# A change to a kernel

A Trainium2 kernel in raw Bass. Each change is traced through the code before it is run; then its result is given, and at the end why.

## The inputs

The reference program's inputs, by name, type and shape:

~~~text
x: float32 [4, 256, 256]
ctx_1024: float32 [4, 256, 128]
pos_1xS: int32 [1, 256]
mask_BxS_ik0: int32 [4, 256]
mask_BxS2_bk0: bool [4, 256]
L0_xattn_W_mem: float32 [256, 128]
L0_xattn_W_gate: float32 [256, 512]
L0_xattn_b_gate: float32 [256]
L0_xattn_norm_w: float32 [256]
L1_xattn_ln_in_w: float32 [256]
L1_xattn_ln_post_attn_w: float32 [256]
L1_xattn_ln_post_cross_w: float32 [256]
L1_xattn_v_qkv: float32 [256, 768]
L1_xattn_l_qkv: float32 [256, 768]
L1_xattn_v_dense: float32 [256, 256]
L1_xattn_l_dense: float32 [256, 256]
L1_xattn_cq_w: float32 [256, 128]
L1_xattn_ckv_w: float32 [128, 256]
L1_xattn_cdense_w: float32 [128, 256]
L1_xattn_v_gate: float32 [256, 688]
L1_xattn_v_up: float32 [256, 688]
L1_xattn_v_down: float32 [688, 256]
L1_xattn_l_gate: float32 [256, 688]
L1_xattn_l_up: float32 [256, 688]
L1_xattn_l_down: float32 [688, 256]
L2_xattn_ln_q_g: float32 [256]
L2_xattn_ln_q_b: float32 [256]
L2_xattn_Wq: float32 [256, 1024]
L2_xattn_Wkv: float32 [128, 2048]
L2_xattn_Wo: float32 [1024, 256]
L2_xattn_attn_gate: float32 [1]
L2_xattn_ln_ff_g: float32 [256]
L2_xattn_ln_ff_b: float32 [256]
L2_xattn_W1: float32 [256, 1024]
L2_xattn_W2: float32 [1024, 256]
L2_xattn_ff_gate: float32 [1]
L3_xattn_W_mem: float32 [256, 128]
L3_xattn_W_gate: float32 [256, 512]
L3_xattn_b_gate: float32 [256]
L3_xattn_norm_w: float32 [256]
~~~

## The kernel

This version passes the check below. Parts that the changes do not touch are left out, as marked.

~~~python
from contextlib import ExitStack
from itertools import chain
import numpy as np
import concourse.bass as bass
from concourse import mybir
F32 = mybir.dt.float32
F32R = mybir.dt.float32r
BF16 = mybir.dt.bfloat16
I32 = mybir.dt.int32
U8 = mybir.dt.uint8
ALU = mybir.AluOpType
ACT = mybir.ActivationFunctionType
AX = mybir.AxisListType
P = 128
BATCH, S, D = 4, 256, 256
C = 128
LANES = 2
PAIRS = BATCH // LANES
DC = D // P
ST = S // P
# ... lines 21 to 34 left out
V_PAD = 56
VROW = V_PAD + HEADS * P
def columns(*sizes):
    at = [0]
    for s in sizes:
# ... lines 40 to 45 stand in the diff
(M_VDOWN, M_LDOWN, M_DOWN_END) = columns(IC * D, (IC - 1) * D)
(Q_WQ, Q_WKV, Q_END) = columns(DC * INNER, 2 * INNER)
(F_WO, F_W1, F_W2, F_END) = columns(NC2 * D, DC * INNER, NC2 * D)
VECTORS = ["L0_xattn_b_gate", "L0_xattn_norm_w", "L1_xattn_ln_in_w", "L1_xattn_ln_post_cross_w",
           "L1_xattn_ln_post_attn_w", "L2_xattn_ln_q_g", "L2_xattn_ln_q_b", "L2_xattn_ln_ff_g",
# ... lines 51 to 54 left out
(K_IDENT, K_ONES, K_ROT, K_OWN16, K_OWN8, K_SEL, K_HALF, K_IOTA, K_EPS, K_END) = columns(
# ... lines 56 to 59 left out
(T_COS, T_SIN, T_PLACE, T_END) = columns(ST * P, ST * P, 4 * PLACE_COLS)
(KB_IDENT, KB_CAUSAL, KB_CAUSAL_T, KB_SEL, KB_ONEROW, KB_END) = columns(P, P, P, 8, P)
class Signal:
    def __init__(self, sem, per_pass):
        self.sem, self.per_pass = sem, per_pass
    def at(self, it, k):
        return self.sem, it * self.per_pass + k
class Steps:
    def __init__(self, engine, raised, it):
        self.engine, self.raised, self.it, self.n = engine, raised, it, 0
    def done(self, instruction):
        self.n += 1
        instruction.then_inc(self.raised.sem, 1)
        self.engine.wait_ge(*self.raised.at(self.it, self.n))
# ... lines 74 to 78 left out
PLAN = {
    ("self", 0): {"rotate": 0, "split": 2, "stack": 4, "max": 6, "heads": 2, "turn": 14, "end": 15},
    ("early", 1): {"rotate": 0, "split": 3, "stack": 5, "end": 7},
    ("self", 1): {"max": 0, "heads": 1, "turn": 16, "end": 17},
    ("cross", 0): {"dense": 2, "norm": 4, "project": 6, "stack": 7, "max": 9, "heads": 3, "turn": 15, "end": 17},
    ("cross", 1): {"dense": 2, "norm": 4, "project": 6, "stack": 7, "max": 9, "heads": 3, "turn": 15, "end": 17},
# ... lines 85 to 93 left out
def heads_at(plan, step, heads):
    if step < plan.get("max", plan["end"]):
        return []
    n = plan["heads"]
    return range(n * (step - plan["max"]), min(heads, n * (step - plan["max"] + 1)))
# ... lines 99 to 105 stand in the diff
            return stack.enter_context(nc.sbuf_tensor(name, [P, cols], dt))
        def signal(name, per_pass=1):
            return Signal(stack.enter_context(nc.semaphore(name)), per_pass)
        gm_w = sb("gm_w", GM_END)
        attn_w = sb("attn_w", A_END)
# ... lines 111 to 117 left out
        tanh_gates = sb("tanh_gates", 2)
        weights_in = {n: signal(f"weights_in_{n}") for n in ("gm", "l1a", "l1m", "l1d", "l2q", "l2f")}
        const_in = signal("const_in")
        onehot_ready = signal("onehot_ready")
        trig_done = signal("trig_done")
# ... lines 123 to 128 stand in the diff
            def __init__(self, t):
                self.t = t
                def s(name, per_pass=1):
                    return signal(f"{name}_{'AB'[t]}", per_pass)
                def m(name, cols, dt=F32):
                    return sb(f"{name}_{'AB'[t]}", cols, dt)
                self.ps = stack.enter_context(nc.psum_tensor(f"ps_{'AB'[t]}", [P, 4, 512], F32))
                self.x = m("x", DC * S)
                self.ctx = m("ctx", S)
# ... lines 138 to 140 left out
                self.v = m("v", ST * VROW)
                self.xin = self.v[:, 0:DC * S]
                self.expert_i = self.v[:, DC * S:DC * S + S].bitcast(I32)
                self.big = m("big", NC2 * S)
                self.big2 = m("big2", NC2 * S)
                self.probs = m("probs", 2 * 512)
                self.xn = m("xn", DC * S)
                self.xv = m("xv", DC * S)
                self.xl = m("xl", DC * S)
# ... lines 150 to 153 left out
                self.keep_col = m("keep_col", ST, U8)
                self.keep_row = m("keep_row", S, U8)
                self.key_bias = m("key_bias", ST)
                self.mask_row = m("mask_row", S, BF16)
                self.max = m("max", ST * HEADS)
                self.max_parts = m("max_parts", ST * 32, BF16)
                self.max_rows = m("max_rows", S, BF16)
                self.stat = m("stat", 8)
                self.inputs_in = s("inputs_in")
                self.masks_in = s("masks_in")
                self.out_in_dram = s("out_in_dram", 16)
                self.v_cleared = s("v_cleared", 2)
# ... lines 166 to 173 stand in the diff
                self.gm_probs = s("gm_probs", 2)
# ... lines 175 to 181 stand in the diff
                self.sq_ready = s("sq_ready", 7)
                self.sumsq_done = s("sumsq_done", 7)
                self.rstd_ready = s("rstd_ready", 7)
                self.normed = s("normed", 7)
# ... lines 186 to 221 left out
                self.added_done = s("added_done", 5)
# ... lines 223 to 233 left out
            def chunk(self, tile, c, lo=0, hi=S):
                return tile[:, c * S + lo:c * S + hi]
            def half(self, bank, h, lo=0, hi=S):
                return self.ps[:, bank, h * S + lo:h * S + hi]
            def values(self, a, h, kt):
                at = kt * VROW + V_PAD + h * P - HEAD_DIM[a] * (h % GROUP[a])
                return self.v[:, at:at + P]
            def slots(self, kt, lo, width):
# ... lines 242 to 247 stand in the diff
            return tile[:, at + chunk * width + lo:at + chunk * width + hi]
        def up_unit(m):
            n = 8 if m < IC - 1 else 4
            return ffn_w[:, 0:M_END].rearrange("p (n i) -> p n i", i=I_PAD)[:, 0:n, m * P:(m + 1) * P]
# ... lines 252 to 264 left out
        block = stack.enter_context(nc.Block())
        @block.sync
        def _(sp):
            for L in lanes:
                sp.sem_inc(L.out_in_dram.sem, 16)
            sp.dma_start(const[:], const_d).then_inc(const_in.sem, 16)
            sp.dma_start(pos_i[:], pos_d.rearrange("a s -> (a s)").partition_broadcast(P))\
                .then_inc(const_in.sem, 16)
            sp.dma_start(lanes[1].big[:, 0:T_END], trig_d).then_inc(const_in.sem, 16)
            sp.dma_start(gm_w[:], gm_d[0]).then_inc(weights_in["gm"].sem, 16)
            with sp.Fori(0, PAIRS) as it:
                for L in lanes:
                    n = it * LANES + L.t
                    sp.dma_start(L.ctx[:], ctx_d[bass.ds(n, 1)].rearrange("a p n -> (a p) n"))\
# ... lines 279 to 284 stand in the diff
                                 expert_d[bass.ds(n, 1)].rearrange("a s -> (a s)").partition_broadcast(P))\
                        .then_inc(L.masks_in.sem, 16)
                    sp.dma_start(L.keep_col[:], keep_col_d[bass.ds(n, 1)].bitcast(U8).rearrange("a (p n) -> (a p) n", p=P))\
                        .then_inc(L.masks_in.sem, 16)
                    sp.dma_start(L.keep_row[0:1, :], keep_row_d[bass.ds(n, 1)].bitcast(U8)).then_inc(L.masks_in.sem, 16)
                sp.dma_start(attn_w[:], l1a_d).then_inc(weights_in["l1a"].sem, 16)
                sp.dma_start(ffn_w[:], l1m_d).then_inc(weights_in["l1m"].sem, 16)
                for L in lanes:
                    sp.wait_ge(*L.gate_done.at(it, 1))
                sp.dma_start(gm_w[:], gm_d[1]).then_inc(weights_in["gm"].sem, 16)
                sp.wait_ge(*lanes[1].pv_done.at(it, 2 * HEADS))
                sp.dma_start(down_w[:, 0:M_DOWN_END], l1d_d).then_inc(weights_in["l1d"].sem, 16)
                for L in lanes:
                    sp.wait_ge(*L.added_done.at(it, 2))
                sp.dma_start(attn_w[:, 0:Q_END], l2q_d).then_inc(weights_in["l2q"].sem, 16)
# ... lines 300 to 305 stand in the diff
            sp.wait_ge(weights_in["gm"].sem, 16 + PAIRS * 32)
            for L in lanes:
                sp.wait_ge(L.out_in_dram.sem, 16 + PAIRS * 16)
        @block.gpsimd
        def _(pool):
            def wait(sem, value):
                pool.wait_ge(sem, value)
                pool.sem_inc(pool_waits.sem, 1)
            with pool.Fori(0, PAIRS) as it:
                for L in lanes:
                    nc.gpsimd.memset(L.max_rows[:], 0.0)
                    nc.gpsimd.memset(L.mask_row[:], 0.0).then_inc(L.rows_cleared.sem, 1)
                for L in lanes:
# ... lines 319 to 321 left out
                    for kt in range(ST):
                        last = nc.gpsimd.memset(L.slots(kt, 64, HEAD_DIM[SELF]), 1.0)
                    last.then_inc(L.v_cleared.sem, 1)
                def resize_for_cross(L):
                    wait(*L.pv_done.at(it, HEADS))
                    for kt in range(ST):
# ... lines 328 to 330 left out
                def resize_for_latent(L):
                    wait(*L.pv_done.at(it, 2 * HEADS))
                    if L.t == 1:
                        for M in lanes:
                            wait(*M.added_done.at(it, 3))
                    for kt in range(ST):
                        last = nc.gpsimd.memset(L.slots(kt, 64, HEAD_DIM[LATENT]), 1.0)
                    last.then_inc(L.v_resized.sem, 1)
                def stacked_keys(L, a):
                    n = 0 if a == SELF else 4
                    own = K_OWN16 if a == SELF else K_OWN8
                    for h in range(HEADS):
# ... lines 343 to 348 left out
                        nc.gpsimd.tensor_scalar(L.chunk(L.kz, h), L.chunk(L.big, t), const[:, mask:mask + 1],
                                                const[:, maxima:maxima + 1], ALU.mult, ALU.add)\
                            .then_inc(L.key_ready.sem, 1)
                def latent_keys_lo(L, half):
                    wait(*L.scores_t.at(it, 2 * HEADS + 8 * half))
                    for h in range(8):
                        if h % 4 == 0:
                            wait(*L.k2_lo.at(it, 2 * half + h // 4 + 1))
                        nc.gpsimd.tensor_scalar(L.chunk(L.kz, 8 + h), L.chunk(L.big, 4 + h // 2),
                                                const[:, K_HALF + h % 2:K_HALF + h % 2 + 1], None, ALU.mult)\
# ... lines 359 to 361 left out
                for L in lanes:
# ... lines 363 to 370 left out
                for L in lanes:
                    wait(*L.pv_done.at(it, 3 * HEADS))
        @block.tensor
        def _(pe):
            mm = nc.tensor.matmul
            pe.wait_ge(const_in.sem, 80)
            pe.wait_ge(onehot_ready.sem, 1)
            for half, table in enumerate((T_COS, T_SIN)):
                for c in range(ST):
                    last = mm(lanes[0].half(0, half), lanes[1].big[:, table + c * P:table + (c + 1) * P],
                              lanes[0].chunk(lanes[0].big, c), start=(c == 0), stop=(c == ST - 1))
# ... lines 382 to 439 stand in the diff
                        .then_inc(L.sumsq_done.sem, 1)
                def layer_norm_sum(L, n):
                    pe.wait_ge(*L.added.at(it, 3 + n))
                    pe.wait_ge(*L.v_saved.at(it, 6))
                    for c in range(DC):
                        last = mm(L.half(3, 0), ones, L.chunk(L.x, c), start=(c == 0), stop=(c == DC - 1))
                    last.then_inc(L.sum_done.sem, 1)
                def product(out, weights, n, width, lo, L):
                    terms = [(i, a, b) for i in range(4) for a, b in ((0, 0), (0, 1), (1, 0))]
                    for t, (i, a, b) in enumerate(terms):
                        at = (n + i) * width + lo
                        last = mm(out, weights(a)[:, at:at + P], L.x_part(i, b), start=(t == 0),
                                  stop=(t == len(terms) - 1))
                    return last
                def self_qkv(L):
                    if L.t == 0:
                        pe.wait_ge(weights_in["l1a"].sem, it * 16 + 16)
                    pe.wait_ge(*L.split_v.at(it, 1))
                    parts = [(A_VQKV, L.xv, c) for c in range(DC)] + [(A_LQKV, L.xl, c) for c in range(DC)]
                    for m in range(4):
                        for i, (at, src, c) in enumerate(parts):
                            if m == 0 and i == DC:
                                pe.wait_ge(*L.split.at(it, 1))
                            last = mm(L.half(m // 2, m % 2), w(attn_w, at, c, m * P, (m + 1) * P, 3 * D),
                                      L.chunk(src, c), start=(i == 0), stop=(i == 3))
# ... lines 465 to 467 left out
                    for kt in range(ST):
                        for i, (at, src, c) in enumerate(parts):
                            last = mm(L.half(3, kt), L.chunk(src, c, kt * P, (kt + 1) * P),
                                      w(attn_w, at, c, 2 * D, 3 * D, 3 * D), start=(i == 0), stop=(i == 3))
                        if kt == ST - 1:
# ... lines 473 to 479 left out
                def stack_queries_and_keys(L, a):
# ... lines 481 to 486 left out
                    chunks = tiles // 4
# ... lines 488 to 589 left out
                def self_dense(L):
# ... lines 591 to 600 left out
                    last.then_inc(L.added_done.sem, 1)
# ... lines 602 to 612 left out
                def cross_dense(L):
# ... lines 614 to 617 left out
                    last.then_inc(L.added_done.sem, 1)
# ... lines 619 to 631 left out
                def experts_down(L):
                    if L.t == 0:
                        pe.wait_ge(weights_in["l1d"].sem, it * 16 + 16)
                    for m in range(DC):
                        i = 0
                        for k in range(IC):
# ... lines 638 to 643 left out
                            if m == DC - 1 and k == IC - 1:
                                last.then_inc(L.added_done.sem, 1)
                            yield
                def latent_v(L):
                    if L.t == 0:
                        pe.wait_ge(weights_in["l2q"].sem, it * 16 + 16)
# ... lines 650 to 676 left out
                def latent_dense(L):
                    if L.t == 0:
                        pe.wait_ge(weights_in["l2f"].sem, it * 16 + 16)
                    pe.wait_ge(*L.head_out.at(it, GROUP_BASE[LATENT] + HEADS))
                    for m in range(DC):
                        for k in range(NC2):
                            last = mm(L.half(0, m), w(ffn_w, F_WO, k, m * P, (m + 1) * P, D),
                                      L.chunk(L.big2, k), start=(k == 0), stop=(k == NC2 - 1))
                    last.then_inc(L.added_done.sem, 1)
                def ffn_up(L):
                    pe.wait_ge(*L.x_lo.at(it, 2))
                    for m in range(NC2):
# ... lines 689 to 692 left out
                        for t, (c, a, b) in enumerate(terms):
                            last = mm(L.half(m // 2, m % 2), L.unit(u, a)[:, c * 512 + at:c * 512 + at + P],
# ... lines 695 to 698 left out
                def ffn_down(L):
                    for m in range(DC):
                        for k in range(NC2):
                            if m == 0 and k % 2 == 0:
                                pe.wait_ge(*L.gelu_ready.at(it, k // 2 + 1))
                            last = mm(L.half(0, m), w(ffn_w, F_W2, k, m * P, (m + 1) * P, D),
                                      L.chunk(L.big, k), start=(k == 0), stop=(k == NC2 - 1))
                            if m == DC - 1 and k == NC2 - 1:
                                last.then_inc(L.added_done.sem, 1)
                            if k % 4 == 3:
                                yield
                def each(stage, *args):
# ... lines 711 to 721 stand in the diff
                    for step in range(plan["end"]):
                        if step == plan.get("rotate"):
                            rotate_halves(L)
                        if step == plan.get("stack"):
# ... lines 726 to 731 left out
                def to_cross(L):
                    plan = PLAN["cross", L.t]
                    for step in range(plan["end"]):
# ... lines 735 to 740 left out
                        if step == plan["stack"]:
# ... lines 742 to 793 left out
                each(sum_squares, 0)
# ... lines 795 to 810 left out
                each(sum_squares, 6)
        @block.scalar
        def _(act):
            fn = nc.scalar.activation
# ... lines 815 to 817 left out
            fn(tanh_gates[:], vec[:, VEC_GATES:VEC_GATES + 2], ACT.Tanh).then_inc(tanh_ready.sem, 1)
            act.wait_ge(trig_done.sem, 1)
            fn(cos[:], lanes[0].half(0, 0), ACT.Copy)
            fn(place[:], lanes[1].big[:, T_PLACE:T_END], ACT.Copy)
            fn(sin[:], lanes[0].half(0, 1), ACT.Copy).then_inc(trig_ready.sem, 1)
            with act.Fori(0, PAIRS) as it:
                step = Steps(act, act_step, it)
# ... lines 825 to 843 stand in the diff
                    for c in range(DC):
                        last = fn(L.chunk(L.xl, c), L.half(1, c), ACT.Sigmoid, bias=vec[:, bg + c:bg + c + 1])
                    last.then_inc(L.gate_saved.sem, 1)
                def rstd(L, n):
# ... lines 848 to 851 left out
                    step.done(fn(L.rstd[:], L.half(2, 0), ACT.Ln, bias=eps, scale=1.0 / D))
                    fn(L.rstd[:], L.rstd[:], ACT.Exp, scale=-0.5).then_inc(L.rstd_ready.sem, 1)
                def x_hi(L):
                    act.wait_ge(*L.split.at(it, 3))
                    fn(L.q[:, 0:512], L.xv[:], ACT.Copy)
                    fn(L.q[:, 512:1024], L.xl[:], ACT.Copy).then_inc(L.x_hi.sem, 1)
                def xn_hi(L):
                    act.wait_ge(*L.normed.at(it, 6))
                    fn(L.q[:, 0:512], L.xn[:], ACT.Copy).then_inc(L.x_hi.sem, 1)
                def w1_hi(L, u):
                    act.wait_ge(weights_in["l2f"].sem, it * 16 + 16)
                    act.wait_ge(*L.scores_t.at(it, 3 * HEADS))
                    fn(L.unit(IC + u, 0).rearrange("p (n i) -> p n i", i=512), w1_unit(u), ACT.Copy)\
                        .then_inc(L.w_hi.sem, 1)
                def up_hi(L, m):
                    act.wait_ge(weights_in["l1m"].sem, it * 16 + 16)
# ... lines 868 to 870 left out
                    fn(L.unit(m, 0)[:, 0:n * P].rearrange("p (n i) -> p n i", i=P), up_unit(m), ACT.Copy)\
                        .then_inc(L.w_hi.sem, 1)
                def qk_save(L):
                    for j in range(2):
                        yield
                        act.wait_ge(*L.qk_done.at(it, j + 1))
                        fn(L.big[:, j * 512:(j + 1) * 512], L.ps[:, j, :], ACT.Copy)\
# ... lines 878 to 881 left out
                def self_hi(L):
                    act.wait_ge(*L.rotated.at(it, 1))
                    fn(L.parts[:, 0:1024], L.big[:, 1024:2048], ACT.Copy).then_inc(L.hi_ready.sem, 1)
                def cross_hi(L):
                    act.wait_ge(*L.cross_done.at(it, 1))
                    act.wait_ge(*L.scores_t.at(it, HEADS))
                    fn(L.parts[:, 0:512], L.ps[:, 0, :], ACT.Copy).then_inc(L.hi_ready.sem, 1)
# ... lines 889 to 925 left out
                def max_save(L, block):
# ... lines 927 to 929 left out
                    if a == LATENT:
                        act.wait_ge(*L.rows_cleared.at(it, 1))
                        fn(L.max_rows[0:32, :], turned, ACT.Copy).then_inc(L.max_saved.sem, 2)
# ... lines 933 to 937 left out
                def probabilities(L, block):
                    a, h0, heads = BLOCKS[block]
                    def exps(h):
# ... lines 941 to 945 left out
                        if a == LATENT:
                            for kt in range(ST):
                                last = fn(dst[:, (1 - kt) * S:(2 - kt) * S], L.half(h % 2, 1 - kt), ACT.Exp,
                                          bias=L.key_bias[:, kt:kt + 1], scale=SCALE[a])
                        else:
                            lo = P if a == SELF else 0
                            last = fn(dst[:, lo:512], L.ps[:, h % 2, lo:512], ACT.Exp, scale=SCALE[a])
                        last.then_inc(L.probs_ready.sem, 1)
                    def reciprocals(g):
# ... lines 955 to 958 left out
                        step.done(fn(r, L.ps[64:P, 2 + g % 2, 0:S], ACT.Ln))
                        fn(r, r, ACT.Exp, scale=-1.0).then_inc(L.recip_ready.sem, 1)
# ... lines 961 to 966 left out
                def silu(L):
                    for m in range(IC):
# ... lines 969 to 975 left out
                        fn(L.probs[0:rows, (m % 2) * 512:(m % 2) * 512 + S], L.half(m % 4, 0)[0:rows],
                           ACT.Silu).then_inc(L.silu_ready.sem, 1)
                        yield
                def gelu(L):
                    for j in range(4):
                        act.wait_ge(*L.w1_done.at(it, j + 1))
                        fn(L.big[:, j * 512:(j + 1) * 512], L.ps[:, j, :], ACT.Gelu)\
                            .then_inc(L.gelu_ready.sem, 1)
                        yield
                def each(stage, *args):
# ... lines 986 to 994 stand in the diff
                def to_self(L, name="self"):
                    plan = PLAN[name, L.t]
                    for step in range(plan["end"]):
                        if step == plan.get("split"):
                            self_hi(L)
                        if step == plan.get("stack"):
# ... lines 1001 to 1005 left out
                def to_cross(L):
                    plan = PLAN["cross", L.t]
                    for step in range(plan["end"]):
# ... lines 1009 to 1012 left out
                        if step == plan["stack"]:
# ... lines 1014 to 1091 left out
        def _(dve):
            tt = nc.vector.tensor_tensor
# ... lines 1094 to 1096 left out
            for c in range(ST):
                last = ts(lanes[0].chunk(lanes[0].big, c), pos_i[:], const[:, K_IOTA:K_IOTA + 1], float(c * P),
# ... lines 1099 to 1104 left out
            with dve.Fori(0, PAIRS) as it:
                step = Steps(dve, vec_step, it)
                def masks(L):
                    dve.wait_ge(L.inputs_in.sem, it * 32 + 32)
                    dve.wait_ge(L.masks_in.sem, it * 48 + 48)
                    step.done(ts(L.sq[:, 0:S], L.expert_i[:], 1.0, None, ALU.is_equal))
                    tt(L.is_v[:, 0:S - 1], L.sq[:, 0:S - 1], L.sq[:, 1:S], ALU.mult)
                    nc.vector.memset(L.is_v[:, S - 1:S], 0.0)
                    ts(L.key_bias[:], L.keep_col[:], 0.0, -BIG * SCALE[LATENT], ALU.is_equal, ALU.mult)
                    dve.wait_ge(*L.rows_cleared.at(it, 1))
                    ins = ts(L.mask_row[0:1, :], L.keep_row[0:1, :], 0.0, -BIG, ALU.is_equal, ALU.mult)
                    ins.then_inc(L.masks_ready.sem, 1)
                    dve.wait_ge(*L.masks_ready.at(it, 1))
                def gm_max(L, g):
                    dve.wait_ge(*L.gm_scores.at(it, g + 1))
                    step.done(nc.vector.tensor_reduce(L.stat[:, 0:2], L.ps[:, 2, :].rearrange(
                        "p (q k) -> p q k", q=ST), AX.X, ALU.max))
                    ts(L.stat[:, 2:4], L.stat[:, 0:2], -D ** -0.5, None, ALU.mult).then_inc(L.gm_max.sem, 1)
                def gm_normalise(L, g):
                    dve.wait_ge(*L.gm_exp.at(it, 2 * g + 2))
                    step.done(nc.vector.reciprocal(L.stat[:, 6:8], L.stat[:, 4:6]))
                    for qt in range(ST):
                        last = ts(L.chunk(L.big, qt), L.chunk(L.big, qt), L.stat[:, 6 + qt:7 + qt], None, ALU.mult)
                    last.then_inc(L.gm_probs.sem, 1)
                def gm_turned_save(L, g):
                    dve.wait_ge(*L.gm_turned.at(it, g + 1))
                    nc.vector.tensor_copy(L.big[:, 512:1024], L.ps[:, 3, :]).then_inc(L.gm_turned_saved.sem, 1)
# ... lines 1132 to 1138 stand in the diff
                    tt(L.chunk(L.sq, 0), L.chunk(L.sq, 0), L.chunk(L.sq, 1), ALU.add).then_inc(L.sq_ready.sem, 1)
                def normalise(L, n, src, dst, weight, bias=None):
                    at = VEC[weight]
                    dve.wait_ge(*L.rstd_ready.at(it, n + 1))
                    for c in range(DC):
                        last = stt(out=L.chunk(dst, c), in0=L.chunk(src, c), scalar=vec[:, at + c:at + c + 1],
                                   in1=L.rstd[:], op0=ALU.mult, op1=ALU.mult)
                    if bias:
                        step.done(last)
# ... lines 1148 to 1152 left out
                def split(L, n, src):
                    tt(lines(L.xv[:], DC), lines(src, DC), spread(L.is_v[:], DC), ALU.mult)\
                        .then_inc(L.split_v.sem, 1)
                    dve.wait_ge(*L.split_v.at(it, n))
                    tt(L.xl[:], src, L.xv[:], ALU.subtract).then_inc(L.split.sem, 1)
                def x_lo(L):
                    dve.wait_ge(*L.x_hi.at(it, 1))
                    tt(L.q[:, 1024:1536], L.xv[:], L.q[:, 0:512].bitcast(F32), ALU.subtract)
                    tt(L.q[:, 1536:2048], L.xl[:], L.q[:, 512:1024].bitcast(F32), ALU.subtract)\
                        .then_inc(L.x_lo.sem, 1)
                def xn_lo(L):
                    dve.wait_ge(*L.x_hi.at(it, 2))
                    tt(L.q[:, 1024:1536], L.xn[:], L.q[:, 0:512].bitcast(F32), ALU.subtract)\
                        .then_inc(L.x_lo.sem, 1)
                def w1_lo(L, u):
                    dve.wait_ge(*L.w_hi.at(it, IC + u + 1))
                    hi, lo = (L.unit(IC + u, part).rearrange("p (n i) -> p n i", i=512) for part in range(2))
                    tt(lo, w1_unit(u), hi.bitcast(F32), ALU.subtract).then_inc(L.w_lo.sem, 1)
                def up_lo(L, m):
# ... lines 1172 to 1175 left out
                    tt(lo, up_unit(m), hi.bitcast(F32), ALU.subtract).then_inc(L.w_lo.sem, 1)
# ... lines 1177 to 1201 left out
                def latent_keys_hi(L, half):
                    dve.wait_ge(*L.scores_t.at(it, 2 * HEADS + 8 * half))
                    for h in range(8):
                        if h % 4 == 0:
                            dve.wait_ge(*L.k_saved.at(it, 6 + 2 * half + h // 4 + 1))
                        ts(L.chunk(L.kz, h), L.chunk(L.big, h // 2), const[:, K_HALF + h % 2:K_HALF + h % 2 + 1],
                           None, ALU.mult).then_inc(L.key_ready.sem, 1)
                def latent_k_lo(L, half):
                    for j in range(2):
                        dve.wait_ge(*L.k_saved.at(it, 6 + 2 * half + j + 1))
                        tt(L.big[:, 1024 + j * 512:1024 + (j + 1) * 512], L.ps[:, j, :],
                           L.big[:, j * 512:(j + 1) * 512], ALU.subtract).then_inc(L.k2_lo.sem, 1)
# ... lines 1214 to 1226 left out
                def maxima(L, block, h):
# ... lines 1228 to 1243 left out
                    tt(parts[:, :, 1, :], mx, parts[:, :, 0, :], ALU.subtract).then_inc(L.max_split.sem, 1)
                def head_outputs(L, block):
                    a, h0, heads = BLOCKS[block]
                    for h in range(heads + 1):
                        if h >= 1 and h % GROUP[a] == 0:
# ... lines 1249 to 1251 left out
                            tt(L.big2[lo:lo + 64, (g // 2) * S:(g // 2 + 1) * S], L.ps[0:64, 2 + g % 2, 0:S],
                               L.recip[0:64, (g % 2) * S:(g % 2 + 1) * S], ALU.mult).then_inc(L.head_out.sem, 1)
# ... lines 1254 to 1257 left out
                def add(L, n):
                    dve.wait_ge(*L.added_done.at(it, n + 1))
                    src = L.ps[:, 2:4, 0:S] if n == 2 else L.ps[:, 0, :].rearrange("p (c s) -> p c s", s=S)
# ... lines 1261 to 1298 left out
                def each(stage, *args):
                    for L in lanes:
                        stage(L, *args)
# ... lines 1302 to 1422 left out
def tables():
# ... lines 1424 to 1436 left out
    for at, table in ((T_COS, np.cos(emb)), (T_SIN, np.sin(emb))):
# ... lines 1438 to 1451 left out
    for j in range(4):
        for i, one in enumerate(PLACE_BLOCKS):
            at = T_PLACE + j * PLACE_COLS + 32 * i
            trig[32 * j + np.arange(32), at + np.arange(32)] = float(one)
    b[:, KB_CAUSAL:KB_CAUSAL + P] = np.where(rows[None, :] > rows[:, None], -BIG, 0.0)
    b[:, KB_CAUSAL_T:KB_CAUSAL_T + P] = np.where(rows[:, None] > rows[None, :], -BIG, 0.0)
# ... lines 1458 to 1460 left out
    return const, (b.view(np.uint32) >> 16).astype(np.uint16), trig
def kernel(**inputs):
    import concourse.bacc as _bacc
    from concourse.bass_utils import run_bass_kernel_spmd as _run
    a = {k: np.asarray(v) for k, v in inputs.items()}
    def chunks(m):
        k = m.shape[0] // P
        return m.reshape(k, P, m.shape[1]).transpose(1, 0, 2).reshape(P, k * m.shape[1])
    def padded(m, rows, cols):
        out = np.zeros((rows, cols), m.dtype)
# ... lines 1471 to 1474 left out
        at = (IC - 1) * P + 64
        out[at:at + REST] = second[HIDDEN - REST:]
        return out
    def pack(*parts):
        return np.ascontiguousarray(np.concatenate(parts, axis=1))
# ... lines 1480 to 1482 left out
    arrays = {
        "x": np.ascontiguousarray(a["x"].transpose(0, 2, 1).reshape(BATCH, DC, P, S)
                                  .transpose(0, 2, 1, 3).reshape(BATCH, P, DC * S)),
        "ctx": np.ascontiguousarray(a["ctx_1024"].transpose(0, 2, 1)),
        "pos": np.ascontiguousarray(a["pos_1xS"]),
        "expert": np.ascontiguousarray(a["mask_BxS_ik0"]),
        "keep_row": np.ascontiguousarray(a["mask_BxS2_bk0"]).view(np.uint32),
# ... lines 1490 to 1495 stand in the diff
        "l1m": pack(*[chunks(paired(a[f"{one}{e}_gate"].T, a[f"{one}{e}_up"].T).T) for e in "vl"],
                    *[chunks(padded(a[f"{one}{e}_up"], D, I_PAD)) for e in "vl"]),
        "l1d": pack(chunks(paired(a[one + "v_down"], a[one + "l_down"])),
                    chunks(a[one + "l_down"][:(IC - 1) * P])),
        "l2q": pack(chunks(a[two + "Wq"]), a[two + "Wkv"]),
        "l2f": pack(chunks(a[two + "Wo"]), chunks(a[two + "W1"]), chunks(a[two + "W2"])),
        "vec": pack(*[a[n].reshape(DC, P).T for n in VECTORS],
                    *[np.broadcast_to(a[two + n].reshape(1, 1), (P, 1)) for n in ("attn_gate", "ff_gate")]),
# ... lines 1504 to 1508 left out
    args = [nc.dram_tensor(f"in_{n}", v.shape, mybir.dt.from_np(v.dtype), kind="ExternalInput").ap()
            for n, v in arrays.items()]
    args.append(nc.dram_tensor("out_0", (BATCH, P, DC * S), F32, kind="ExternalOutput").ap())
    build(nc, *args)
    r = _run(nc, [{f"in_{n}": v for n, v in arrays.items()}], core_ids=[0])
    got = r.results[0]["out_0"]
    return got.reshape(BATCH, P, DC, S).transpose(0, 3, 2, 1).reshape(BATCH, S, D)
~~~

## The check

Each version is built for the chip and then run in the instruction-level simulator with its race detector on. The run must end, and the outputs must be finite and agree with the reference within bounds. A version can fail by a data race, a semaphore race, a deadlock, NaN or inf, wrong values, a read of memory that it has not written, or a refusal by the build. The simulator fills memory that was never written with NaN and refuses most reads of bytes that still belong to an earlier tile. The race detector takes semaphore waits and drains, with what follows from them, as order. Queue order serves between TensorE's matmuls and transposes, except in the row-tile case below; on another engine it does not order a compute instruction's write after an earlier compute instruction's read, whatever the distance. It also counts as data races, when nothing orders them, two engines on one PSUM bank and 32-partition quadrant, reads included; two matmuls from different row tiles of one tiling mode into one bank and quadrant; and two Pool instructions in which different Q7 cores both read or both write the same 16 partitions, the cores being counted from each operand's start partition. A wait on an engine's compute instruction covers its earlier compute instructions. Most reads of SBUF or PSUM bytes last written under another tensor's name are refused, padding included.

## Change 1, to the kernel above

~~~diff
--- before.py
+++ after.py
@@ -40,6 +40,7 @@
         at.append(at[-1] + s)
     return at
 GM_MEM, GM_GATE, GM_END = columns(D, 2 * DC * D)
+(B_CTX, B_MEM, B_QUERY, B_READ, B_FOLD, B_END) = columns(ST * C, DC * C, S, S, D)
 (A_VQKV, A_LQKV, A_VDENSE, A_LDENSE, A_CQ, A_CKV, A_CDENSE, A_END) = columns(
     DC * 3 * D, DC * 3 * D, DC * D, DC * D, DC * P, 2 * P, D)
 (M_VGATE, M_LGATE, M_VUP, M_LUP, M_END) = columns(*[DC * I_PAD] * 4)
@@ -99,7 +100,7 @@
 def alone(stage):
     for _ in stage:
         pass
-def build(nc, x_d, ctx_d, pos_d, expert_d, keep_row_d, keep_col_d, gm_d, l1a_d, l1m_d, l1d_d, l2q_d, l2f_d,
+def build(nc, x_d, ctx_d, pos_d, expert_d, keep_row_d, keep_col_d, gm_d, gmx_d, ctxm_d, l1a_d, l1m_d, l1d_d, l2q_d, l2f_d,
           vec_d, const_d, constb_d, trig_d, out_d):
     with ExitStack() as stack:
         def sb(name, cols, dt=F32):
@@ -123,6 +124,8 @@
         trig_ready = signal("trig_ready")
         tanh_ready = signal("tanh_ready")
         pool_waits = signal("pool_waits")
+        fold_done = signal("fold_done", 2)
+        fold_saved = signal("fold_saved", 2)
         vec_step = signal("vec_step", 74)
         act_step = signal("act_step", 58)
         class Lane:
@@ -166,8 +169,11 @@
                 self.rows_cleared = s("rows_cleared")
                 self.v_resized = s("v_resized", 2)
                 self.masks_ready = s("masks_ready")
-                self.mem_done = s("mem_done", 4)
-                self.mem_saved = s("mem_saved", 4)
+                self.gm_in = s("gm_in", 64)
+                self.gm_query = s("gm_query", 2)
+                self.gm_query_saved = s("gm_query_saved", 2)
+                self.gm_read = s("gm_read", 2)
+                self.gm_read_saved = s("gm_read_saved", 2)
                 self.gm_scores = s("gm_scores", 2)
                 self.gm_max = s("gm_max", 2)
                 self.gm_exp = s("gm_exp", 4)
@@ -175,7 +181,6 @@
                 self.gm_turned = s("gm_turned", 2)
                 self.gm_turned_saved = s("gm_turned_saved", 2)
                 self.gm_context = s("gm_context", 2)
-                self.gm_context_saved = s("gm_context_saved", 2)
                 self.gate_done = s("gate_done", 2)
                 self.gate_saved = s("gate_saved", 2)
                 self.sum_done = s("sum_done", 2)
@@ -242,6 +247,7 @@
                 at = kt * VROW + V_PAD
                 return self.v[:, at:at + HEADS * P].rearrange("p (h c) -> p h c", c=P)[:, :, lo:lo + width]
         lanes = A, B = [Lane(t) for t in range(LANES)]
+        fold = A.big2[:, B_FOLD:B_END]
         pos_i = lanes[0].xv[:, 0:S].bitcast(I32)
         down_w = lanes[1].v
         def w(tile, at, chunk, lo, hi, width):
@@ -279,6 +285,9 @@
                         .then_inc(L.inputs_in.sem, 16)
                     sp.dma_start(L.xin[:], x_d[bass.ds(n, 1)].rearrange("a p n -> (a p) n"))\
                         .then_inc(L.inputs_in.sem, 16)
+                    sp.dma_start(L.big2[:, B_MEM:B_QUERY], gmx_d[0]).then_inc(L.gm_in.sem, 16)
+                    sp.dma_start(L.big2[:, B_CTX:B_MEM], ctxm_d[bass.ds(n, 1)].rearrange("a p n -> (a p) n"))\
+                        .then_inc(L.gm_in.sem, 16)
                 for L in lanes:
                     n = it * LANES + L.t
                     sp.dma_start(L.expert_i[:],
@@ -300,6 +309,12 @@
                 for L in lanes:
                     sp.wait_ge(*L.up_done.at(it, IC))
                 sp.dma_start(ffn_w[:, 0:F_END], l2f_d).then_inc(weights_in["l2f"].sem, 16)
+                for L in lanes:
+                    n = it * LANES + L.t
+                    sp.wait_ge(*L.added_done.at(it, 4))
+                    sp.dma_start(L.big2[:, B_MEM:B_QUERY], gmx_d[1]).then_inc(L.gm_in.sem, 16)
+                    sp.dma_start(L.big2[:, B_CTX:B_MEM], ctxm_d[bass.ds(n, 1)].rearrange("a p n -> (a p) n"))\
+                        .then_inc(L.gm_in.sem, 16)
                 for L in lanes:
                     sp.wait_ge(*L.gate_done.at(it, 2))
                 sp.dma_start(gm_w[:], gm_d[0]).then_inc(weights_in["gm"].sem, 16)
@@ -382,58 +397,62 @@
             last.then_inc(trig_done.sem, 1)
             with pe.Fori(0, PAIRS) as it:
                 pe.wait_ge(trig_ready.sem, 1)
-                def memory_projection(L, g):
-                    if L.t == 0:
-                        pe.wait_ge(weights_in["gm"].sem, it * 32 + 16 * (g + 1))
+                def gm_query(L, g):
+                    x = L.xin if g == 0 else L.x
                     if g == 0:
                         pe.wait_ge(L.inputs_in.sem, it * 32 + 32)
                     else:
                         pe.wait_ge(*L.added.at(it, 5))
+                    pe.wait_ge(L.gm_in.sem, it * 64 + 32 * (g + 1))
                     for c in range(DC):
-                        last = mm(L.half(0, c), gm_w[:, GM_MEM + c * P:GM_MEM + (c + 1) * P], L.ctx[:, 0:S],
+                        last = mm(L.half(0, 0), L.big2[:, B_MEM + c * C:B_MEM + (c + 1) * C], L.chunk(x, c),
+                                  start=(c == 0), stop=(c == DC - 1))
+                    last.then_inc(L.gm_query.sem, 1)
+                def gm_scores(L, g):
+                    pe.wait_ge(*L.gm_query_saved.at(it, g + 1))
+                    for qt in range(ST):
+                        last = mm(L.half(2, qt), L.big2[:, B_QUERY + qt * P:B_QUERY + (qt + 1) * P], L.ctx[:],
                                   start=True, stop=True)
-                    last.then_inc(L.mem_done.sem, 1)
-                    for kt in range(ST):
-                        last = mm(L.half(1, kt), L.ctx[:, kt * P:(kt + 1) * P], gm_w[:, GM_MEM:GM_MEM + D],
-                                  start=True, stop=True)
-                    last.then_inc(L.mem_done.sem, 1)
-                def gm_scores(L, g):
-                    x = L.xin if g == 0 else L.x
-                    pe.wait_ge(*L.mem_saved.at(it, 2 * g + 1))
-                    for qt in range(ST):
-                        for c in range(DC):
-                            last = mm(L.half(2, qt), L.chunk(x, c, qt * P, (qt + 1) * P),
-                                      L.chunk(L.big2, c), start=(c == 0), stop=(c == DC - 1))
                     last.then_inc(L.gm_scores.sem, 1)
+                def gm_fold(g):
+                    pe.wait_ge(weights_in["gm"].sem, it * 32 + 16 * (g + 1))
+                    for c in range(DC):
+                        last = mm(A.half(3, 0), A.big2[:, B_MEM + c * C:B_MEM + (c + 1) * C],
+                                  gm_w[:, GM_GATE + (DC + c) * D:GM_GATE + (DC + c + 1) * D],
+                                  start=(c == 0), stop=(c == DC - 1))
+                    last.then_inc(fold_done.sem, 1)
                 def gm_turn(L, g):
                     pe.wait_ge(*L.gm_probs.at(it, g + 1))
+                    if L.t == 0:
+                        pe.wait_ge(*fold_saved.at(it, g + 1))
                     for kt in range(ST):
                         for qt in range(ST):
                             last = nc.tensor.transpose(L.half(3, kt, qt * P, (qt + 1) * P),
                                                        L.chunk(L.big, qt, kt * P, (kt + 1) * P), ident)
                     last.then_inc(L.gm_turned.sem, 1)
-                def gm_context(L, g):
-                    pe.wait_ge(*L.mem_saved.at(it, 2 * g + 2))
+                def gm_read(L, g):
                     pe.wait_ge(*L.gm_turned_saved.at(it, g + 1))
+                    for kt in range(ST):
+                        last = mm(L.half(0, 0), L.big2[:, B_CTX + kt * C:B_CTX + (kt + 1) * C],
+                                  L.chunk(L.big, 2 + kt), start=(kt == 0), stop=(kt == ST - 1))
+                    last.then_inc(L.gm_read.sem, 1)
+                def gm_gate(L, g):
+                    x = L.xin if g == 0 else L.x
+                    for f in range(DC):
+                        for c in range(DC):
+                            mm(L.half(1, c), w(gm_w, GM_GATE, f, c * P, (c + 1) * P, D), L.chunk(x, f),
+                               start=(f == 0 and c == 0), stop=False, skip_group_check=True)
+                def gm_gate_rest(L, g):
+                    pe.wait_ge(*L.gm_read_saved.at(it, g + 1))
+                    read = L.big2[:, B_READ:B_READ + S]
                     for c in range(DC):
-                        for kt in range(ST):
-                            last = mm(L.half(0, c), L.chunk(L.big2, 2 + kt, c * P, (c + 1) * P),
-                                      L.chunk(L.big, 2 + kt), start=(kt == 0), stop=(kt == ST - 1))
+                        last = mm(L.half(1, c), fold[:, c * P:(c + 1) * P], read,
+                                  start=False, stop=True, skip_group_check=True)
+                    last.then_inc(L.gate_done.sem, 1)
+                    for c in range(DC):
+                        last = mm(L.half(0, c), gm_w[:, GM_MEM + c * P:GM_MEM + (c + 1) * P], read,
+                                  start=True, stop=True)
                     last.then_inc(L.gm_context.sem, 1)
-                def gm_gate(L, g, c, features):
-                    x = L.xin if g == 0 else L.x
-                    if features[0] < DC:
-                        pe.wait_ge(*L.mem_saved.at(it, 2 * g + 2))
-                    if features[-1] >= DC:
-                        pe.wait_ge(*L.gm_context_saved.at(it, g + 1))
-                    for f in features:
-                        src = L.chunk(x, f) if f < DC else L.chunk(L.xv, f - DC)
-                        last = mm(L.half(1, c), w(gm_w, GM_GATE, f, c * P, (c + 1) * P, D), src,
-                                  start=(f == 0), stop=(f == 2 * DC - 1))
-                    return last
-                def gm_gate_rest(L, g):
-                    gm_gate(L, g, 0, range(DC, 2 * DC))
-                    gm_gate(L, g, 1, range(2 * DC)).then_inc(L.gate_done.sem, 1)
                 def sum_squares(L, n):
                     pe.wait_ge(*L.sq_ready.at(it, n + 1))
                     mm(L.half(2, 0), ones, L.chunk(L.sq, 0), start=True, stop=True)\
@@ -711,11 +730,12 @@
                     for L in lanes:
                         stage(L, *args)
                 def gated_memory(g):
-                    each(memory_projection, g)
+                    each(gm_query, g)
                     each(gm_scores, g)
-                    each(gm_gate, g, 0, range(DC))
+                    gm_fold(g)
+                    each(gm_gate, g)
                     each(gm_turn, g)
-                    each(gm_context, g)
+                    each(gm_read, g)
                     each(gm_gate_rest, g)
                 def to_self(L, name="self"):
                     plan = PLAN[name, L.t]
@@ -825,19 +845,20 @@
                 nc.scalar.preload_act_table_set("natural_log_exp_and_others")
                 def table(name):
                     nc.scalar.preload_act_table_set(name)
-                def memory_save(L, g):
-                    for j in range(2):
-                        act.wait_ge(*L.mem_done.at(it, 2 * g + j + 1))
-                        fn(L.big2[:, j * 512:(j + 1) * 512], L.ps[:, j, :], ACT.Copy)\
-                            .then_inc(L.mem_saved.sem, 1)
+                def gm_query_save(L, g):
+                    act.wait_ge(*L.gm_query.at(it, g + 1))
+                    fn(L.big2[:, B_QUERY:B_QUERY + S], L.half(0, 0), ACT.Copy).then_inc(L.gm_query_saved.sem, 1)
+                def gm_fold_save(g):
+                    act.wait_ge(*fold_done.at(it, g + 1))
+                    fn(fold, A.half(3, 0), ACT.Copy).then_inc(fold_saved.sem, 1)
                 def gm_exp(L, g):
                     act.wait_ge(*L.gm_max.at(it, g + 1))
                     for qt in range(ST):
                         fn(L.chunk(L.big, qt), L.half(2, qt), ACT.Exp, bias=L.stat[:, 2 + qt:3 + qt],
                            scale=D ** -0.5, accum_out=L.stat[:, 4 + qt:5 + qt]).then_inc(L.gm_exp.sem, 1)
-                def gm_context_save(L, g):
-                    act.wait_ge(*L.gm_context.at(it, g + 1))
-                    fn(L.xv[:], L.ps[:, 0, :], ACT.Copy).then_inc(L.gm_context_saved.sem, 1)
+                def gm_read_save(L, g):
+                    act.wait_ge(*L.gm_read.at(it, g + 1))
+                    fn(L.big2[:, B_READ:B_READ + S], L.half(0, 0), ACT.Copy).then_inc(L.gm_read_saved.sem, 1)
                 def gm_sigmoid(L, g):
                     bg = VEC[["L0_xattn_b_gate", "L3_xattn_b_gate"][g]]
                     act.wait_ge(*L.gate_done.at(it, g + 1))
@@ -986,9 +1007,10 @@
                     for L in lanes:
                         stage(L, *args)
                 def gated_memory(g):
-                    each(memory_save, g)
+                    each(gm_query_save, g)
                     each(gm_exp, g)
-                    each(gm_context_save, g)
+                    gm_fold_save(g)
+                    each(gm_read_save, g)
                     table("sigmoid_and_others")
                     each(gm_sigmoid, g)
                     table("natural_log_exp_and_others")
@@ -1132,7 +1154,8 @@
                 def gm_fuse(L, g):
                     x = L.xin if g == 0 else L.x
                     dve.wait_ge(*L.gate_saved.at(it, g + 1))
-                    step.done(tt(L.xl[:], L.xl[:], L.xv[:], ALU.mult))
+                    dve.wait_ge(*L.gm_context.at(it, g + 1))
+                    step.done(tt(L.xl[:], L.xl[:], L.ps[:, 0, :], ALU.mult))
                     step.done(tt(L.xl[:], L.xl[:], x[:], ALU.add))
                 def square(L, src):
                     step.done(tt(L.sq[:], src[:], src[:], ALU.mult))
@@ -1490,6 +1513,9 @@
         "keep_col": np.ascontiguousarray(
             a["mask_BxS2_bk0"].reshape(BATCH, ST, P).transpose(0, 2, 1)).reshape(BATCH, S).view(np.uint32),
         "gm": np.stack([pack(a[f"L{n}_xattn_W_mem"].T, chunks(a[f"L{n}_xattn_W_gate"].T)) for n in (0, 3)]),
+        "gmx": np.stack([np.ascontiguousarray(chunks(a[f"L{n}_xattn_W_mem"])) for n in (0, 3)]),
+        "ctxm": np.ascontiguousarray(a["ctx_1024"].reshape(BATCH, ST, P, C).transpose(0, 2, 1, 3)
+                                     .reshape(BATCH, P, ST * C)),
         "l1a": pack(chunks(a[one + "v_qkv"]), chunks(a[one + "l_qkv"]), chunks(a[one + "v_dense"]),
                     chunks(a[one + "l_dense"]), chunks(a[one + "cq_w"]), a[one + "ckv_w"],
                     a[one + "cdense_w"]),
~~~

### Trace

1. The hunks, in order.
- The `columns` hunk carves `big2` into B_CTX, B_MEM, B_QUERY, B_READ and B_FOLD.
- `build` gains `gmx_d` and `ctxm_d`.
- New semaphores are `fold_done`, `fold_saved`, `gm_in` (64 per pass), `gm_query`, `gm_query_saved`, `gm_read` and `gm_read_saved`. Gone are `mem_done`, `mem_saved` and `gm_context_saved`.
- `fold` names columns of `A.big2`.
- SP gains two DMAs per lane at the loop head, and two more per lane after `added_done.at(it, 4)`.
- PE replaces memory projection, context and gate by query, scores, fold, gate, turn, read and gate rest, on banks 0 to 3 of each lane.
- ACT saves query, fold and read into `big2`; the `xv` save goes.
- DVE's `gm_fuse` now reads `L.ps[:, 0, :]` after `gm_context`.
- The host adds arrays `gmx` and `ctxm` between `gm` and `l1a`, matching the parameter order.

2. Space and shapes. With ST = DC = 2, C = 128 and S = D = 256, the parts start at 0, 256, 512, 768 and 1024, and B_END is 1280. `gelu` fills four 512-column pieces with the NC2 chunks, so NC2 is 8 and `big2` has 2048 columns. It fits. `gmx[n]` is [128, 2*128], which matches B_MEM's 256 columns; `ctxm` is [BATCH, 128, 256], which matches B_CTX.

3. Is the algebra kept? Query: the sum over c of `W_mem[c]` (128 x C) transposed times x chunk c gives [C, S]. Scores: query columns transposed times `ctx` [C, S] gives [128, 256] per qt. Fold: `W_mem` chunk transposed times the second half of the gate weights (`DC + c`) gives [C, D]. Read: `B_CTX` chunk [keys, C] transposed times turned probabilities gives [C, S]. Then `fold[:, c*P:(c+1)*P]` transposed times read is the gate's memory part, and `gm_w[GM_MEM + c*P]` transposed times read is the context chunk. The products agree with the old ones by associativity.

4. Accumulation flags in bank 1. Four matmuls run in `gm_gate`: (f,c) = (0,0) with start, then (0,1), (1,0), (1,1) without. Does (0,1) add onto stale data? The Trainium skill's PSUM page says the first flagged matmul clears the bits of the whole 2 KiB bank on the written quadrants, so (0,1) finds clear bits and overwrites. The later ones accumulate, and `gm_gate_rest` adds with `start=False`. Between them `gm_turn` and `gm_read` touch banks 3 and 0 only. Sound.

5. `gm_in` counts. At `it` = 0 SP issues two DMAs for each lane, reaching 32; PE waits for 0*64 + 32. The next two reach 64 only behind `added_done.at(it, 4)`, and PE waits for 64 at g = 1. At `it` = 1 the values are 96 and 128. Can the second pair satisfy the first wait early? It is issued only after `added_done` 4, which PE reaches long after passing the first wait. Closed.

6. Are `big2`'s bytes free for the DMAs? The g = 1 pair follows `latent_dense`'s increment, the fourth of five on `added_done` (self, cross, experts, latent, ffn). That matmul reads `big2` through `L.chunk(L.big2, k)` and waits on `head_out`, so DVE's writes are before it too. The loop-head pair follows SP's waits on `gate_done.at(it, 2)` of both lanes; `gm_query`, `gm_fold` and `gm_read` are all earlier on PE than those increments. B_READ, which PE reads after `gate_done`, lies outside columns 0 to 511. Closed.

7. The fold in bank 3 of lane A. PE increments `fold_done`, ACT saves and increments `fold_saved`, and A's `gm_turn` waits on it before writing bank 3. Lane B's use of `fold` follows on PE after that wait. ACT's order is query saves, exps, then the fold save; the exps depend on `gm_scores`, which PE issues before the fold. No cycle arises: `gm_fold` needs only `weights_in["gm"]` and B_MEM.

8. Bank 0. `gm_query` writes it, ACT reads it, and `gm_read` comes behind `gm_turned_saved`, downstream of the query save through scores, max, exp and probabilities. The context matmuls come behind `gm_read_saved`. DVE reads behind `gm_context`. ACT's sigmoid reads bank 1 while PE writes bank 0, which are different banks. At the next pass PE's `gm_query` follows `each(sum_squares, 6)`, whose `sq_ready` waits come after `gm_fuse` on DVE. Closed.

9. The moved reads of `gm_w`. Before, `gm_w`'s last reader in a round was the gate matmul carrying `gate_done`, since `memory_projection` read GM_MEM much earlier. SP relies on it:
`for L in lanes: sp.wait_ge(*L.gate_done.at(it, 1))`
`sp.dma_start(gm_w[:], gm_d[1])`
Now `gm_gate_rest` does `last.then_inc(L.gate_done.sem, 1)` and after it
`last = mm(L.half(0, c), gm_w[:, GM_MEM + c * P:GM_MEM + (c + 1) * P], read, ...)`, ending in `gm_context`. Does anything hold the DMA until those reads finish?

10. Run of `it` = 0, g = 0. PE order: A's fold matmuls, A.gate_done = 1, A's two GM_MEM matmuls, B's fold matmuls, B.gate_done = 1, B's two GM_MEM matmuls, B.gm_context = 1. SP passes once A.gate_done and B.gate_done are both 1. A's GM_MEM reads come before B's gate matmuls, so B's increment covers them. B's two come after that increment and are covered by no SP wait. The DMA writes all of `gm_w`, columns 0 to GM_END, which includes GM_MEM to GM_MEM + 255. SP waits on no `gm_context` in the printed code, and between the two quoted lines there is no other wait. The read and the write are therefore unordered.

11. The g = 1 round has the same shape: `gate_done.at(it, 2)` then `gm_d[0]` into `gm_w`. DMA latency would probably let the reads finish first, so the values may be right, but between a matmul's read and a DMA's write the detector accepts only semaphore order and drains, and here there are none.

12. Weighing. Shapes, algebra, accumulation bits, `gm_in` counts and bank 0 all hold. The SP write into `gm_w` against lane B's GM_MEM matmuls is unordered on every schedule, first in the first pass. The forecast is a data race on `gm_w` in SBUF.

Verdict before the run: it fails with a data race (chance of passing: 4 in 100).

### Result

The version failed with a data race.

~~~text
RaceCondition: Single-core race (core 0)
WRITE(gm_w) without proper synchronization with prior op READ(gm_w) which is PE instruction #41, but this WRITE is only synchronized with PE instructions through #40. The current op is SDMA packets on HWDGE queue of SP (qSPDynamicHW) engines 0,1,2,3,4,5,6,7,8,9,10,11,12,13,14,15 (#20 on engine 0).
Prior Instruction I-487 :  PE Matmult out=[dt.float32@ps_B_set:[[2048, 128], [1, 256]]] in=[dt.float32@big2_B_set+768:[[2048, 128], [1, 256]], dt.float32@gm_w_set:[[1280, 128], [1, 128]]] start_tensor_calc=True stop_tensor_calc=True tile_size=(128, 128) tile_position=(0, 0) 
Current Instruction I-117 :  SP DMACopy wait:S[gate_done_B]>=R[SP_tmp_77] out=[dt.float32@gm_w_set:[[1280, 128], [1, 1280]]] in=[dt.float32@in_gm_set+163840:[[1280, 128], [1, 1280]]] queue=qSPDynamicHW mode=Copy oob_is_err=True cce_op=AluOpType.bypass single_packet=False ant_dge_precooked=True  update:S[weights_in_gm]+=16
~~~

## Trying a fix

Step 10 found it: I-487 reads `gm_w` at offset 0 for lane B's `gm_context`, while DMA I-117 waits only for `gate_done_B`, hence PE #40 and not #41. SP must wait for `gm_context`; step 11's reload needs the same.

~~~diff
--- before.py
+++ after.py
@@ -300,5 +300,5 @@
                 sp.dma_start(ffn_w[:], l1m_d).then_inc(weights_in["l1m"].sem, 16)
                 for L in lanes:
-                    sp.wait_ge(*L.gate_done.at(it, 1))
+                    sp.wait_ge(*L.gm_context.at(it, 1))
                 sp.dma_start(gm_w[:], gm_d[1]).then_inc(weights_in["gm"].sem, 16)
                 sp.wait_ge(*lanes[1].pv_done.at(it, 2 * HEADS))
@@ -317,5 +317,5 @@
                         .then_inc(L.gm_in.sem, 16)
                 for L in lanes:
-                    sp.wait_ge(*L.gate_done.at(it, 2))
+                    sp.wait_ge(*L.gm_context.at(it, 2))
                 sp.dma_start(gm_w[:], gm_d[0]).then_inc(weights_in["gm"].sem, 16)
             sp.wait_ge(weights_in["gm"].sem, 16 + PAIRS * 32)
~~~

`gm_context` rides on each lane's last `gm_w` matmul, once per round, so counts 1 and 2 of its two per pass match. It follows `gate_done` on PE, so everything the old waits covered stays covered. PE needs neither the following reload nor the next pass's inputs to reach it, so no cycle arises. The main risk is a second fault, hidden because the run stopped in the first round, perhaps against a left-out line. Chance of passing: 86 in 100.

The patched version passed the check.

The run confirms the cause and shows no second fault in the simulator; the patched version was not run on a chip. The patch cures the fault: both `gm_w` reloads now follow the last `gm_w` matmuls of their round. It gives up the overlap of a reload, and of the DMAs that SP issues after it, with the matmuls that still read the buffer, and keeps the whole change. The two hunks passed together, so neither is proven alone.

## Why change 1 failed

The check's rule decides it: a wait on an engine's compute instruction covers that instruction and the engine's earlier compute instructions, not later ones. Before the change, `gate_done` sat on the last `gm_w` matmul of the round, so the same waits protected the reload. The Trainium skill's overview calls unsynchronised access to one memory a real hazard. Whether a chip would be harmed is not settled: two matmuls follow, and its DMA page gives HWDGE about 0.6 µs to the first byte.

The trace in hindsight. The forecast of the trace was right, and steps 9 and 10 decided it: they name the matmuls behind the increment, the write that meets them, and lane A's reads as covered.

Step 8 closes the next pass through `gm_fuse` and `sq_ready`, though the DVE call order is left out. Step 11's remark that latency "would probably let the reads finish first" is a guess. Its g = 1 twin is not in the message; the patched version mends it too. The pass of that version also settles, for the simulator only, the doubts on accumulation, `gm_in`, bank 0 and the fold.

To carry over. When a change adds reads of a buffer after the increment that releases the buffer for reloading, check that the reload waits on an increment that covers the new last reader, such as its own, or one of a later compute instruction on the same engine.
